# A change to a kernel

A Trainium2 kernel in raw Bass. Each change is traced through the code before it is run; then its result is given, and at the end why.

## The inputs

From the reference program:

~~~python
kernel_name = 'mk_adaln_d1_jaxref_r8_9a4510'
~~~

The reference program's inputs, by name, type and shape:

~~~text
L0_attn_x: float32 [8, 512, 128]
L0_attn_norm_w: float32 [128]
L0_attn_Wq: float32 [64, 128]
L0_attn_Wk: float32 [64, 128]
L0_attn_Wv: float32 [64, 128]
L0_attn_wi_w: float32 [1, 128]
L0_attn_wi_b: float32 [1]
L0_attn_wf_w: float32 [1, 128]
L0_attn_wf_b: float32 [1]
L0_attn_Wo: float32 [64, 128]
L0_attn_bo: float32 [64]
L0_attn_Wout: float32 [128, 64]
L0_ffn_Wr: float32 [128, 8]
L0_ffn_br: float32 [8]
L0_ffn_W1: float32 [8, 128, 256]
L0_ffn_b1: float32 [8, 256]
L0_ffn_W2: float32 [8, 256, 128]
L0_ffn_b2: float32 [8, 128]
L0_c: float32 [8, 128]
L0_wmod: float32 [128, 768]
~~~

## The kernel

This version passes the check below. Parts that the changes do not touch are left out, as marked.

~~~python
import concourse.bass as bass
from concourse import mybir
from contextlib import ExitStack
def adaln_mlstm_moe_kernel(
    nc: bass.Bass,
    x_in: bass.AP,
    norm_w: bass.AP,
    Wq: bass.AP,
    Wk: bass.AP,
    Wv: bass.AP,
    wi_w: bass.AP,
    wi_b: bass.AP,
    wf_w: bass.AP,
    wf_b: bass.AP,
    Wo: bass.AP,
    bo: bass.AP,
    Wout: bass.AP,
    Wr: bass.AP,
    br: bass.AP,
    W1: bass.AP,
    b1: bass.AP,
    W2: bass.AP,
# ... lines 23 to 26 left out
):
# ... lines 28 to 30 left out
    ALU = mybir.AluOpType
    ACT = mybir.ActivationFunctionType
    P = 128
    B, T, D = x_in.shape
    DH = Wq.shape[0]
    E = Wr.shape[1]
    FF = W1.shape[2]
    NT = T // P
    NU = FF // P
    N = E * NU
    LAG = 3
    NMOD = wmod.shape[1] // D
    LN_EPS, RMS_EPS = 1e-5, 1e-6
    SCALE = float(DH) ** -0.5
    FAR = 1e30
    NZ = DH + 2
    NS = DH + 1
    LO = 32
    GK = LO + E
    R_C, R_B1, R_WI, R_WF, R_NORM, R_END = 0, B, B + E * NU, B + E * NU + 1, B + E * NU + 2, B + E * NU + 3
    WIDTH = [T - P * j for j in range(NT)]
    START = [sum(WIDTH[:j]) for j in range(NT)]
    NW = sum(WIDTH)
    CONSTS = 8 + E
    POOL_STEPS = (1, 11, 12, 13, 14, 15)
    ctx = ExitStack()
    with ctx:
        def sb(name, shape, dt=fp32):
            return ctx.enter_context(nc.sbuf_tensor(name, shape, dt))
        def sem(name):
            return ctx.enter_context(nc.semaphore(name))
        ident = sb("ident", [P, P])
        ones = sb("ones", [P, P])
        tri = sb("tri", [P, P])
        far = sb("far", [P, P])
# ... lines 66 to 78 left out
        wr_sb = sb("wr_sb", [D, E])
# ... lines 80 to 103 left out
        gateT = sb("gateT", [GK, B * T], fp32r)
# ... lines 105 to 113 left out
        rms = sb("rms", [P, NT])
        rms2 = sb("rms2", [P, NT])
        rms_inv = sb("rms_inv", [P, NT])
        qT = sb("qT", [DH, T])
        kT = sb("kT", [DH, T])
        zg = sb("zg", [P, NT, 2])
        vs = sb("vs", [P, NT, NS])
        zo = sb("zo", [P, NT, DH])
        th = sb("th", [P, NT, DH])
        a_col = sb("a_col", [P, NT])
        m_row = sb("m_row", [1, T])
        mb = sb("mb", [P, NT, P])
        ew = sb("ew", [P, NW])
# ... lines 127 to 131 left out
        h2T = sb("h2T", [D, T])
        lg = sb("lg", [P, NT, E])
# ... lines 134 to 141 left out
        gates = sb("gates", [P, NT, E])
# ... lines 143 to 148 left out
        bank = [ctx.enter_context(nc.psum_tensor(f"bank{k}", [P, 512], fp32)) for k in range(8)]
        up_bank, gate_bank, y_bank = bank[0:2], bank[2:4], bank[4]
        bA, bB, bC = bank[5], bank[6], bank[7]
# ... lines 152 to 186 left out
        s_xn = [sem(f"s_xn{k}") for k in range(2)]
        s_xT = sem("s_xT")
# ... lines 189 to 193 left out
        s_mse = sem("s_mse")
        s_rms = sem("s_rms")
        s_rms2 = sem("s_rms2")
        s_ob = sem("s_ob")
        s_vz = sem("s_vz")
        s_z = sem("s_z")
        s_v = sem("s_v")
        s_zo = sem("s_zo")
        s_th = sem("s_th")
        s_F = sem("s_F")
        s_a = sem("s_a")
        s_aT = sem("s_aT")
        s_M = sem("s_M")
        s_Mb = sem("s_Mb")
        s_mask = sem("s_mask")
        s_E = sem("s_E")
        s_S = sem("s_S")
        s_P = sem("s_P")
# ... lines 212 to 220 left out
        s_h2 = sem("s_h2")
        s_h2hi = sem("s_h2hi")
        s_h2lo = sem("s_h2lo")
        s_lgp = sem("s_lgp")
        s_lg = sem("s_lg")
# ... lines 226 to 233 left out
        s_gates = sem("s_gates")
        s_gT = sem("s_gT")
        s_ghi = sem("s_ghi")
        s_glo = sem("s_glo")
# ... lines 238 to 240 left out
        s_hg = sem("s_hg")
# ... lines 242 to 251 left out
        out_v = out.rearrange("b (j p) d -> b p j d", p=P)
        def row(ap, b):
            return ap[:, bass.ds(b * T, T)]
        def bcast(ap, n):
            return ap.unsqueeze(2).to_broadcast([ap.shape[0], ap.shape[1], n])
        def wait_apart(eng, of, value):
            value = eng.to_reg(value)
            eng.wait_ge(s_const, CONSTS)
            eng.wait_ge(of, value)
        def los(n, by_pool):
            return sum(1 for m in range(n + 1) if (m % N in POOL_STEPS) == by_pool)
        def last_turns(body):
            body(B - 3, True, True, False, lambda n: True)
            body(B - 2, True, False, False, lambda n: True)
            body(B - 1, False, False, False, lambda n: n < N)
        @block.sync
        def _(sp):
            def load_x(b, n, of):
                sp.dma_start(x_all[:, b * T:(b + n) * T].rearrange("p (j d) -> p j d", j=n * NT),
                             x_v[b:b + n].rearrange("b p j d -> p b j d").rearrange("p b j d -> p (b j) d")).then_inc(of, 16)
# ... lines 272 to 276 left out
            load_x(1, 1, s_x_row1)
            sp.dma_start(wr_sb[:, :], Wr).then_inc(s_bc, 16)
            sp.dma_start(zb_bc[:, 0:1], wi_b.partition_broadcast(P)).then_inc(s_bc, 16)
            sp.dma_start(zb_bc[:, 1:2], wf_b.partition_broadcast(P)).then_inc(s_bc, 16)
# ... lines 281 to 285 left out
            sp.dma_start(b2_raw[0:E, :], b2).then_inc(s_b2, 16)
            sp.dma_start(b2_raw[LO:LO + E, :], b2).then_inc(s_b2, 16)
            load_x(2, B - 2, s_x_rest)
            with sp.Fori(0, B) as b:
                sp.wait_ge(s_o, b + 1)
                sp.dma_start(out_v[bass.ds(b, 1)].rearrange("b p j d -> p (b j) d"),
                             row(x_all, b).rearrange("p (j d) -> p j d", j=NT)).then_inc(s_out, 16)
            sp.wait_ge(s_out, 16 * B)
        @block.gpsimd
        def _(pool):
            g = nc.gpsimd
            g.memset(ident[:, :], 0.0).then_inc(s_pool, 1)
            g.memset(tri[:, :], 1.0).then_inc(s_pool, 1)
            g.memset(far[:, :], 0.0).then_inc(s_pool, 1)
            g.memset(sel, 0.0).then_inc(s_pool, 1)
            g.memset(minus_half[:, :], -0.5).then_inc(s_const, 1)
            pool.wait_ge(s_pool, 4)
            g.affine_select(out=ident[:, :], in_=ident[:, :], compare_op=ALU.not_equal, fill=1.0, base=0,
                            pattern=[[-1, P]], channel_multiplier=1).then_inc(s_const, 1)
            g.memset(ones[:, :], 1.0).then_inc(s_const, 1)
            g.memset(mean_col[:, :], 1.0 / D).then_inc(s_const, 1)
            g.memset(neg_row[:, :], -3e38).then_inc(s_const, 1)
# ... lines 308 to 313 left out
            g.affine_select(out=sel, in_=sel, compare_op=ALU.not_equal, fill=1.0, base=0,
                            pattern=[[-1, E], [0, P]], channel_multiplier=1).then_inc(s_pool, 1)
            pool.wait_ge(s_pool, 5)
            g.affine_select(out=sel, in_=sel, compare_op=ALU.not_equal, fill=1.0, base=-LO,
                            pattern=[[-1, E], [0, P]], channel_multiplier=1).then_inc(s_const, 1)
            pool.wait_ge(s_const, CONSTS)
            def norm(k, b):
                wait_apart(pool, s_mv[k], b + 1)
                g.tensor_scalar(var_eps[k][:, :], mv[k][:, :, 1], LN_EPS, None, ALU.add).then_inc(s_ve[k], 1)
                g.tensor_tensor(xc[k][:, :, :], row(x_all, b).rearrange("p (j d) -> p j d", j=NT),
                                bcast(mv[k][:, :, 0], D), ALU.subtract).then_inc(s_xc[k], 1)
                pool.wait_ge(s_ve[k], b + 1)
                g.tensor_tensor(rstd[k][:, :], var_eps[k][:, :], minus_half[:, :], ALU.pow).then_inc(s_rs[k], 1)
                pool.wait_ge(s_xc[k], b + 1)
                wait_apart(pool, s_rs[k], b + 1)
                g.tensor_tensor(xn[k][:, :, :], xc[k][:, :, :], bcast(rstd[k][:, :], D), ALU.mult).then_inc(s_xn[k], 1)
            def body(b, end, start, ahead, live):
                m1, m2 = b + 1, b + 2
                for t in range(LAG, N + LAG):
                    if t == 7 and end:
                        norm(1, m1)
                    if t == 8 and start:
                        pool.wait_ge(s_mse, m2 + 1)
                        g.tensor_tensor(rms[:, :], ms_eps[:, :], minus_half[:, :], ALU.pow).then_inc(s_rms, 1)
                    if t == 9 and ahead:
                        norm(0, b + 3)
                    if t == 10 and end:
                        pool.wait_ge(s_h2, m1 + 1)
                        pool.wait_ge(s_h2hi, m1 + 1)
                        g.tensor_tensor(row(h2_lo, m1), h2T[:, :], row(h2_hi, m1).bitcast(fp32), ALU.subtract).then_inc(s_h2lo, 1)
                    if live(t - 1) and (t - 1) % N in POOL_STEPS:
                        k = (t - 1) % 4
                        pool.wait_ge(s_hghi, b * N + t)
                        g.tensor_tensor(hg_lo[k][:, :], hg[k][:, :], hg_hi[k][:, :].bitcast(fp32), ALU.subtract).then_inc(s_lo_pool, 1)
            norm(0, 0)
            body(-2, False, True, True, lambda n: False)
            g.memset(gateT[:, :].bitcast(fp32), 0.0).then_inc(s_sel, 1)
            pool.wait_ge(s_whi, 1)
            g.tensor_tensor(w1_lo[:, :, :], w1_raw[:, :, :], w1_hi[:, :, :].bitcast(fp32), ALU.subtract).then_inc(s_wlo, 1)
            pool.wait_ge(s_whi, 2)
            g.tensor_tensor(w2_lo[:, :, :, :], w2_raw[:, :, :, :], w2_hi[:, :, :, :].bitcast(fp32), ALU.subtract).then_inc(s_wlo, 1)
            body(-1, True, True, True, lambda n: n >= N)
            with pool.Fori(0, B - 3) as b:
                body(b, True, True, True, lambda n: True)
            last_turns(body)
        @block.scalar
        def _(act):
            a = nc.scalar
            act.dma_start(small_rows[R_WF:R_NORM, :], wf_w).then_inc(s_small, 16)
            act.dma_start(small_rows[R_NORM:R_END, :], norm_w.rearrange("(a n) -> a n", a=1)).then_inc(s_small, 16)
            act.dma_start(qk_raw[0:DH, :], Wq).then_inc(s_wqkvo, 16)
            act.dma_start(qk_raw[DH:2 * DH, :], Wk).then_inc(s_wqkvo, 16)
            act.dma_start(vo_raw[0:DH, :], Wv).then_inc(s_wqkvo, 16)
            act.dma_start(vo_raw[DH:2 * DH, :], Wo).then_inc(s_wqkvo, 16)
            act.dma_start(wout_raw[:, :], Wout).then_inc(s_wqkvo, 16)
            act.wait_ge(s_cols, 1)
            a.activation(tanh_c[:, :], cols[:, R_C:R_C + B], ACT.Tanh, scale=0.5).then_inc(s_tanhc, 1)
            act.wait_ge(s_mods, 1)
            def weights(p, j):
                last = a.activation(ew[:, START[j]:START[j] + P], mb[:, j, :], ACT.Exp, bias=a_col[:, j:j + 1], scale=-1.0)
                if j < NT - 1:
                    last = a.activation(ew[:, START[j] + P:START[j] + WIDTH[j]], bB[:, P * (j + 1):T],
                                        ACT.Exp, bias=a_col[:, j:j + 1], scale=-1.0)
                last.then_inc(s_E, 1)
            def body(b, end, start, ahead, live, weights_hi=False):
                m1, m2 = b + 1, b + 2
                for t in range(LAG, N + LAG):
                    if t == N and end:
                        act.wait_ge(s_gT, m1 + 1)
                        a.activation(row(gateT, m1)[0:E, :], gate_bank[0][0:E, :], ACT.Copy).then_inc(s_ghi, 1)
                    if live(t):
                        n = t % N
                        act.wait_ge(s_up, b * N + (t + 1))
                        a.activation(hid[n % 4][:, :], up_bank[n % 2][:, :], ACT.Relu,
                                     bias=cols[:, R_B1 + n:R_B1 + n + 1]).then_inc(s_hid, 1)
                    if live(t - 1):
                        k = (t - 1) % 4
                        act.wait_ge(s_hg, b * N + t)
                        a.activation(hg_hi[k][:, :], hg[k][:, :], ACT.Copy).then_inc(s_hghi, 1)
                    if t == 4 and end:
                        act.wait_ge(s_hhT, m1 + 1)
                        a.activation(hhT[:, :], bB[0:DH, :], ACT.Copy).then_inc(s_hhc, 1)
                    if t == 5 and start:
                        act.wait_ge(s_xT, m2 + 1)
                        a.activation(hT[:, :], bA[:, :], ACT.Identity, bias=mods[:, 0, bass.ds(m2, 1)],
                                     scale=mods[:, 1, bass.ds(m2, 1)]).then_inc(s_hT, 1)
                    if t == 6 and start:
                        a.activation(sq[:, :], bA[:, :], ACT.Square, bias=mods[:, 0, bass.ds(m2, 1)],
                                     scale=mods[:, 1, bass.ds(m2, 1)]).then_inc(s_sq, 1)
                    if t == 7 and start:
                        act.wait_ge(s_qk, m2 + 1)
                        a.activation(qT[:, :], bB[0:DH, :], ACT.Copy)
                        a.activation(kT[:, :], bB[DH:2 * DH, :], ACT.Copy).then_inc(s_qkT, 1)
                        if weights_hi:
                            act.wait_ge(s_w1, 16)
                            a.activation(w1_hi[:, :, :], w1_raw[:, :, :], ACT.Copy).then_inc(s_whi, 1)
                            act.wait_ge(s_w2, 16)
                            a.activation(w2_hi[:, :, :, :], w2_raw[:, :, :, :], ACT.Copy).then_inc(s_whi, 1)
                    if t == 9 and end:
                        act.wait_ge(s_x2T, m1 + 1)
                        sh, sc = mods[:, 3, bass.ds(m1, 1)], mods[:, 4, bass.ds(m1, 1)]
                        a.activation(h2T[:, :], bC[:, :], ACT.Identity, bias=sh, scale=sc).then_inc(s_h2, 1)
                        a.activation(row(h2_hi, m1), bC[:, :], ACT.Identity, bias=sh, scale=sc).then_inc(s_h2hi, 1)
                    if t == 10 and start:
                        act.wait_ge(s_zo, m2 + 1)
                        a.activation(th[:, :, :], zo[:, :, :], ACT.Tanh, scale=0.5).then_inc(s_th, 1)
                    if t == 12 and end:
                        act.wait_ge(s_td, m1 + 1)
                        a.activation(top_e2[:, :], top_d[:, :], ACT.Exp).then_inc(s_te, 1)
                    if start and t in (14, 15, 16):
                        if t == 14:
                            act.wait_ge(s_mask, m2 + 1)
                        weights(m2, t - 14)
                        if t == 16:
                            weights(m2, 3)
                if live(N - 1):
                    act.wait_ge(s_dn, b * N + N)
                    a.activation(y_sb[:, :], y_bank[:, :], ACT.Copy, scale=mods[:, 5, bass.ds(b, 1)]).then_inc(s_ysb, 1)
            body(-2, False, True, True, lambda n: False, weights_hi=True)
            body(-1, True, True, True, lambda n: n >= N)
            with act.Fori(0, B - 3) as b:
                body(b, True, True, True, lambda n: True)
            last_turns(body)
        @block.vector
        def _(dve):
            v = nc.vector
            def norm_stats(k, b):
                for j in range(NT):
                    last = v.bn_stats(stats[k][:, j, :], x_all[:, bass.ds(b * T + j * P, P)])
                last.then_inc(s_st[k], 1)
            def norm_aggr(k, b):
                wait_apart(dve, s_st[k], b + 1)
                for j in range(NT):
                    last = v.bn_aggr(mv[k][:, j, :], stats[k][:, j, :])
                last.then_inc(s_mv[k], 1)
            dve.wait_ge(s_colsT, 1)
            v.tensor_copy(cols[:, :], bank[0][:, 0:R_END]).then_inc(s_cols, 1)
            dve.wait_ge(s_tanhc, 1)
            v.scalar_tensor_tensor(silu_c[:, :], tanh_c[:, :], 1.0, cols[:, R_C:R_C + B], ALU.add, ALU.mult).then_inc(s_silu, 1)
            dve.wait_ge(s_x0, 16)
            norm_stats(0, 0)
# ... lines 455 to 478 left out
            v.tensor_tensor(mods[:, 2, :], sign_g[:, 0, :], mag_g[:, 0, :], ALU.mult)
            v.tensor_tensor(mods[:, 5, :], sign_g[:, 1, :], mag_g[:, 1, :], ALU.mult).then_inc(s_dve0, 1)
            dve.wait_ge(s_const, CONSTS)
            v.tensor_copy(sel_r[:, :, :], sel).then_inc(s_sel, 1)
            def row_diag():
                dve.wait_ge(s_dve0, 3)
                v.tensor_tensor(diag_ga[:, :, :], ident[:, :].unsqueeze(1).to_broadcast([P, B, D]),
                                bcast(mods[:, 2, :], D), ALU.mult).then_inc(s_diag, 1)
            def row_weights():
                dve.wait_ge(s_gab, 1)
                for n in range(2):
                    v.scalar_tensor_tensor(wout_ga[:, 4 * n:4 * n + 4, :],
                                           bank[n][0:DH, :].rearrange("p (b d) -> p b d", b=4), 0.5,
                                           woutT[:, :].unsqueeze(1).to_broadcast([DH, 4, D]),
                                           ALU.mult, ALU.mult).then_inc(s_wga, 1)
            def b2_parts():
                v.memset(b2_hi[:, :].bitcast(fp32), 0.0)
                v.memset(b2_lo[:, :].bitcast(fp32), 0.0).then_inc(s_b2z, 1)
                dve.wait_ge(s_b2z, 1)
                dve.wait_ge(s_b2, 32)
                v.tensor_copy(b2_hi[0:E, :], b2_raw[0:E, :])
                v.tensor_copy(b2_hi[LO:LO + E, :], b2_raw[LO:LO + E, :]).then_inc(s_b2h, 1)
                dve.wait_ge(s_b2h, 1)
                v.tensor_tensor(b2_lo[0:E, :], b2_raw[0:E, :], b2_hi[0:E, :].bitcast(fp32), ALU.subtract).then_inc(s_b2l, 1)
            def scores_times_weights(m, j):
                src = (bC[:, 0:T], bA[:, 0:WIDTH[1]], bC[:, 0:WIDTH[2]], bA[:, WIDTH[1]:T])[j]
                dve.wait_ge(s_E, m * NT + (j + 1))
                dve.wait_ge(s_S, m * NT + (1, 3, 4, 3)[j])
                w = ew[:, START[j]:START[j] + WIDTH[j]]
                v.tensor_tensor(w, w, src, ALU.mult).then_inc(s_P, 1)
            def body(b, end, start, ahead, live, first=False):
                m1, m2 = b + 1, b + 2
                def middle(t):
                    if end:
                        if t == 3:
                            dve.wait_ge(s_den, m1 * 2 + 2)
                            v.reciprocal(rden[:, :], den[:, :]).then_inc(s_rd, 1)
                        if t == 6:
                            wait_apart(dve, s_x1, m1 + 1)
                            norm_stats(1, m1)
                        if t == 11:
                            dve.wait_ge(s_lgp, m1 + 1)
                            v.tensor_tensor(lg[:, :, :], bB[:, 0:NT * E].rearrange("p (j e) -> p j e", j=NT),
                                            br_bc[:, :].unsqueeze(1).to_broadcast([P, NT, E]), ALU.add).then_inc(s_lg, 1)
                        if t == 12:
                            dve.wait_ge(s_mx, m1 + 1)
                            v.tensor_tensor(top_d[:, :], mx[:, :, 1], mx[:, :, 0], ALU.subtract).then_inc(s_td, 1)
                            for j in range(NT):
                                last = v.max_index(ix[:, j, :], mx[:, j, :], lg[:, j, :])
                            last.then_inc(s_ix, 1)
                        if t == 13:
                            dve.wait_ge(s_te, m1 + 1)
                            v.tensor_scalar(top_s[:, :], top_e2[:, :], 1.0, None, ALU.add).then_inc(s_ts, 1)
                            dve.wait_ge(s_ix, m1 + 1)
                            v.tensor_tensor(gate_a[:, :, :], iota_b, ix[:, :, 0:1].to_broadcast([P, NT, E]), ALU.is_equal)
                            v.tensor_tensor(gate_b[:, :, :], iota_b, ix[:, :, 1:2].to_broadcast([P, NT, E]), ALU.is_equal)
                        if t == 14:
                            dve.wait_ge(s_g1, m1 + 1)
                            v.tensor_tensor(top_g[:, 1, :], top_g[:, 0, :], top_e2[:, :], ALU.mult).then_inc(s_g2, 1)
                            v.tensor_tensor(gate_a[:, :, :], gate_a[:, :, :], bcast(top_g[:, 0, :], E), ALU.mult)
                    if start:
                        if t == 9:
                            dve.wait_ge(s_rms, m2 + 1)
                            v.tensor_tensor(rms2[:, :], rms[:, :], rms[:, :], ALU.mult).then_inc(s_rms2, 1)
                            v.reciprocal(rms_inv[:, :], rms[:, :])
                            v.tensor_copy(vs[:, :, DH], rms[:, :])
                        if t == 10:
                            dve.wait_ge(s_vz, m2 + 1)
                            for j in range(NT):
                                last = v.scalar_tensor_tensor(zg[:, j, :], vz[:, j, DH:NZ], rms[:, j:j + 1],
                                                              zb_bc[:, :], ALU.mult, ALU.add)
                            last.then_inc(s_z, 1)
                        if t in (15, 16, 17):
                            scores_times_weights(m2, t - 15)
                    if ahead and t == 8:
                        norm_stats(0, b + 3)
                def after(t):
                    if end:
                        if t == 3:
                            dve.wait_ge(s_rd, m1 + 1)
                            v.tensor_tensor(hh[:, :, :], uh[:, :, :], bcast(rden[:, :], DH), ALU.mult).then_inc(s_hh, 1)
                        if t == 5:
                            dve.wait_ge(s_x1p, m1 + 1)
                            v.tensor_tensor(row(x_all, m1), row(x_all, m1), bC[:, :], ALU.add).then_inc(s_x1, 1)
                        if t == 6:
                            norm_aggr(1, m1)
                        if t == 11:
                            wait_apart(dve, s_lg, m1 + 1)
                            for j in range(NT):
                                last = v.max(mx[:, j, :], lg[:, j, :])
                            last.then_inc(s_mx, 1)
                        if t == 13:
                            dve.wait_ge(s_ts, m1 + 1)
                            v.reciprocal(top_g[:, 0, :], top_s[:, :]).then_inc(s_g1, 1)
                        if t == 14:
                            dve.wait_ge(s_g2, m1 + 1)
                            v.tensor_tensor(gate_b[:, :, :], gate_b[:, :, :], bcast(top_g[:, 1, :], E), ALU.mult).then_inc(s_gab2, 1)
                    if start:
                        if t == 7:
                            dve.wait_ge(s_ms, m2 + 1)
                            v.tensor_scalar(ms_eps[:, :], bA[:, 0:NT], RMS_EPS, None, ALU.add).then_inc(s_mse, 1)
                        if t == 9:
                            dve.wait_ge(s_ob, m2 + 1)
                            for j in range(NT):
                                last = v.scalar_tensor_tensor(zo[:, j, :], bB[:, j * DH:(j + 1) * DH], rms[:, j:j + 1],
                                                              bo_bc[:, :], ALU.mult, ALU.add)
                            last.then_inc(s_zo, 1)
                        if t == 10:
                            dve.wait_ge(s_rms2, m2 + 1)
                            v.tensor_tensor(vs[:, :, 0:DH], vz[:, :, 0:DH], bcast(rms2[:, :], DH), ALU.mult).then_inc(s_v, 1)
                        if t == 11:
                            dve.wait_ge(s_F, m2 + 1)
                            v.tensor_tensor(a_col[:, :], zg[:, :, 0], bA[:, F0:F0 + NT], ALU.subtract).then_inc(s_a, 1)
                        if t == 12:
                            dve.wait_ge(s_aT, m2 + 1)
                            v.tensor_tensor_scan(m_row[0:1, :], bA[0:1, :], neg_row[0:1, :], -3e38, ALU.max, ALU.max).then_inc(s_M, 1)
                        if t == 13:
                            dve.wait_ge(s_Mb, m2 + 1)
                            v.tensor_tensor(mb[:, :, :], bB[:, :].rearrange("p (j t) -> p j t", j=NT),
                                            far[:, :].unsqueeze(1).to_broadcast([P, NT, P]), ALU.add).then_inc(s_mask, 1)
                        if t == 17:
                            scores_times_weights(m2, 3)
                    if end and t == 14:
                        dve.wait_ge(s_gab2, m1 + 1)
                        v.tensor_tensor(gates[:, :, :], gate_a[:, :, :], gate_b[:, :, :], ALU.add).then_inc(s_gates, 1)
                    if ahead and t == 8:
                        norm_aggr(0, b + 3)
                for t in range(LAG, N + LAG):
                    if t == N and end:
                        dve.wait_ge(s_ghi, m1 + 1)
                        v.tensor_tensor(row(gateT, m1)[LO:LO + E, :], gate_bank[0][0:E, :],
                                        row(gateT, m1)[0:E, :].bitcast(fp32), ALU.subtract).then_inc(s_glo, 1)
                    if live(t):
                        n, k = t % N, t % 4
                        dve.wait_ge(s_gb, b * E + (t // NU + 1))
                        dve.wait_ge(s_hid, b * N + (t + 1))
                        v.tensor_tensor(hg[k][:, :], hid[k][:, :], gate_bank[n // NU % 2][:, :], ALU.mult).then_inc(s_hg, 1)
                    middle(t)
                    if live(t - 1) and (t - 1) % N not in POOL_STEPS:
                        k = (t - 1) % 4
                        dve.wait_ge(s_hghi, b * N + t)
                        v.tensor_tensor(hg_lo[k][:, :], hg[k][:, :], hg_hi[k][:, :].bitcast(fp32), ALU.subtract).then_inc(s_lo_dve, 1)
                    after(t)
                    if first and t == 6:
                        row_diag()
                    if first and t == 14:
                        row_weights()
                    if first and t == 10:
                        b2_parts()
                if start:
# ... lines 629 to 632 left out
                    dve.wait_ge(s_den, m2 * 2 + 1)
                    v.scalar_tensor_tensor(den[:, :], pv[:, :, DH], -1.0, den[:, :], ALU.mult, ALU.max).then_inc(s_den, 1)
                if live(N - 1):
                    dve.wait_ge(s_yT, b + 1)
                    v.tensor_tensor(row(x_all, b), row(x_all, b), bC[:, :], ALU.add).then_inc(s_o, 1)
            F0 = 8
            pv = bA[:, 0:NT * NS].rearrange("p (j n) -> p j n", j=NT)
# ... lines 640 to 650 left out
        def _(pe):
            t_ = nc.tensor
            pe.wait_ge(s_const, 2)
            pe.wait_ge(s_small, 80)
            t_.transpose(bank[0][:, 0:R_END], small_rows[:, :], ident[0:R_END, 0:R_END]).then_inc(s_colsT, 1)
            pe.wait_ge(s_wqkvo, 80)
            t_.transpose(bank[1][:, 0:2 * DH], qk_raw[:, :], ident[:, :])
            t_.transpose(bank[2][:, 0:2 * DH], vo_raw[:, :], ident[:, :])
            t_.transpose(bank[3][0:DH, 0:D], wout_raw[:, :], ident[:, :]).then_inc(s_wT, 1)
            pe.wait_ge(s_silu, 1)
            pe.wait_ge(s_wmod, 16)
# ... lines 662 to 666 left out
            def row_weights():
                pe.wait_ge(s_diag, 1)
                for n in range(2):
                    last = t_.matmul(bank[n][:, :], ones[:, :], diag_ga[:, 4 * n:4 * n + 4, :].rearrange("p b d -> p (b d)"),
                                     start=True, stop=True)
                last.then_inc(s_gab, 1)
            def scores(j, dst):
                t_.matmul(dst, kT[:, j * P:(j + 1) * P], qT[:, j * P:T], start=True, stop=True).then_inc(s_S, 1)
            def chain(b, end, start, t):
# ... lines 676 to 693 left out
                if start:
                    if t == 4:
                        pe.wait_ge(s_xn[0], m2 + 1)
                        if end:
                            pe.wait_ge(s_den, m1 * 2 + 2)
                        for j in range(NT):
                            last = t_.transpose(bA[:, j * P:(j + 1) * P], xn[0][:, j, :], ident[:, :])
                        last.then_inc(s_xT, 1)
                    if t == 6:
                        pe.wait_ge(s_hT, m2 + 1)
                        t_.matmul(bB[:, :], wqk[:, :], hT[:, :], start=True, stop=True).then_inc(s_qk, 1)
                    if t == 7:
                        pe.wait_ge(s_sq, m2 + 1)
# ... lines 707 to 718 left out
                if end:
                    if t == 9:
                        pe.wait_ge(s_xn[1], m1 + 1)
                        for j in range(NT):
                            last = t_.transpose(bC[:, j * P:(j + 1) * P], xn[1][:, j, :], ident[:, :])
                        last.then_inc(s_x2T, 1)
                    if t == 10:
                        pe.wait_ge(s_h2, m1 + 1)
                        if start:
                            pe.wait_ge(s_zo, m2 + 1)
                        for j in range(NT):
                            last = t_.matmul(bB[:, j * E:(j + 1) * E], h2T[:, j * P:(j + 1) * P], wr_sb[:, :], start=True, stop=True)
                        last.then_inc(s_lgp, 1)
                if start:
                    if t == 11:
                        pe.wait_ge(s_v, m2 + 1)
                        pe.wait_ge(s_z, m2 + 1)
                        F = bA[:, F0:F0 + NT]
                        t_.matmul(F, tri[:, :], zg[:, :, 1], start=True, stop=False, skip_group_check=True)
                        for k in range(1, NT):
                            last = t_.matmul(F[:, k:NT], ones[:, :], zg[:, 0:NT - k, 1], start=False, stop=k == NT - 1, skip_group_check=True)
                        last.then_inc(s_F, 1)
                    if t == 12:
                        pe.wait_ge(s_a, m2 + 1)
                        for j in range(NT):
                            last = t_.transpose(bA[0:1, j * P:(j + 1) * P], a_col[:, j:j + 1], ident[:, :])
                        last.then_inc(s_aT, 1)
                        if end:
                            pe.wait_ge(s_h2hi, m1 + 1)
                        scores(0, bC[:, 0:T])
                    if t == 13:
                        if end:
                            pe.wait_ge(s_lg, m1 + 1)
                        else:
                            pe.wait_ge(s_zo, m2 + 1)
                        pe.wait_ge(s_M, m2 + 1)
                        t_.matmul(bB[:, :], ones[0:1, :], m_row[0:1, :], start=True, stop=True).then_inc(s_Mb, 1)
                    if t == 14:
                        scores(1, bA[:, 0:WIDTH[1]])
                        scores(3, bA[:, WIDTH[1]:T])
                    if t == 16:
                        wait_apart(pe, s_P, m2 * NT + 1)
                        scores(2, bC[:, 0:WIDTH[2]])
                    if t == 18:
                        pe.wait_ge(s_P, m2 * NT + NT)
# ... lines 764 to 768 left out
            def body(b, end, start, ahead, live, first=False, opening=False):
                for t in range(LAG, N + LAG):
                    if live(t):
                        n = t % N
                        e, u = divmod(n, NU)
                        own = b if t < N else b + 1
                        if opening and t == N:
                            pe.wait_ge(s_wlo, 2)
                            pe.wait_ge(s_h2lo, 1)
                        if t == N and not opening:
                            wait_apart(pe, s_h2lo, own + 1)
                        if not (opening and t < N + 2):
                            pe.wait_ge(s_hid, b * N + (t - 1))
                        w_hi, w_lo = (w[:, e, u * P:(u + 1) * P] for w in (w1_hi, w1_lo))
                        hx, hl, dst = row(h2_hi, own), row(h2_lo, own), up_bank[n % 2][:, :]
                        t_.matmul(dst, w_hi, hx, start=True, stop=False)
                        t_.matmul(dst, w_lo, hx, start=False, stop=False)
                        t_.matmul(dst, w_hi, hl, start=False, stop=True).then_inc(s_up, 1)
                    if live(t - LAG):
                        n, k = (t - LAG) % N, (t - LAG) % 4
                        e, u = divmod(n, NU)
                        w_hi, w_lo = w2_hi[:, e, u, :], w2_lo[:, e, u, :]
                        pe.wait_ge(s_hghi, b * N + (n + 1))
                        t_.matmul(y_bank[:, :], w_hi, hg_hi[k][:, :], start=n == 0, stop=False)
                        t_.matmul(y_bank[:, :], w_lo, hg_hi[k][:, :], start=False, stop=False)
                        if n == 0:
                            t_.matmul(y_bank[:, :], b2_hi[:, :], row(gateT, b), start=False, stop=False)
                            t_.matmul(y_bank[:, :], b2_lo[:, :], row(gateT, b), start=False, stop=False)
                        if n in POOL_STEPS:
                            pe.wait_ge(s_lo_pool, b * los(N - 1, True) + los(n, True))
                        else:
                            pe.wait_ge(s_lo_dve, b * los(N - 1, False) + los(n, False))
                        t_.matmul(y_bank[:, :], w_hi, hg_lo[k][:, :], start=False, stop=n == N - 1).then_inc(s_dn, 1)
                    if live(t) and t % NU == 0:
                        own, e = (b, t // NU) if t < N else (b + 1, t // NU - E)
                        if t == N:
                            wait_apart(pe, s_glo, own + 1)
                        elif not (opening and t < N + 3):
                            wait_apart(pe, s_hg, b * N + (t - 2))
                        t_.matmul(gate_bank[e % 2][:, :], sel_r[:, e, :], row(gateT, own), start=True, stop=True).then_inc(s_gb, 1)
                    chain(b, end, start, t)
                    if t == N - 1 and end:
                        pe.wait_ge(s_gates, b + 2)
                        if live(N - 1):
                            wait_apart(pe, s_hg, b * N + (N - 2))
                        for k in range(NT):
                            last = t_.transpose(gate_bank[0][0:E, k * P:(k + 1) * P], gates[:, k, :], ident[:, :])
                        last.then_inc(s_gT, 1)
                    if first and t == 9:
                        row_weights()
                if live(N - 1):
                    pe.wait_ge(s_ysb, b + 1)
                    for k in range(NT):
                        last = t_.transpose(bC[:, k * P:(k + 1) * P], y_sb[:, k * P:(k + 1) * P], ident[:, :])
                    last.then_inc(s_yT, 1)
            F0 = 8
# ... lines 825 to 833 left out
_INS = ["L0_attn_x", "L0_attn_norm_w", "L0_attn_Wq", "L0_attn_Wk", "L0_attn_Wv", "L0_attn_wi_w", "L0_attn_wi_b",
        "L0_attn_wf_w", "L0_attn_wf_b", "L0_attn_Wo", "L0_attn_bo", "L0_attn_Wout", "L0_ffn_Wr", "L0_ffn_br",
        "L0_ffn_W1", "L0_ffn_b1", "L0_ffn_W2", "L0_ffn_b2", "L0_c", "L0_wmod"]
def kernel(**inputs):
# ... lines 838 to 843 left out
    for name in _INS:
        a = _np.ascontiguousarray(inputs[name])
        arrays[f"in_{name}_dram"] = a
        args.append(nc.dram_tensor(f"in_{name}_dram", a.shape, _mybir.dt.from_np(a.dtype), kind="ExternalInput").ap())
    shape = inputs["L0_attn_x"].shape
    args.append(nc.dram_tensor("out_0_dram", shape, _mybir.dt.float32, kind="ExternalOutput").ap())
# ... lines 850 to 853 left out
~~~

## The check

Each version is built for the chip and then run in the instruction-level simulator with its race detector on. The run must end, and the outputs must be finite and agree with the reference within bounds. A version can fail by a data race, a semaphore race, a deadlock, NaN or inf, wrong values, a read of memory that it has not written, or a refusal by the build. The simulator fills memory that was never written with NaN and refuses most reads of bytes that still belong to an earlier tile. The race detector takes semaphore waits and drains, with what follows from them, as order. Queue order serves between TensorE's matmuls and transposes, except in the row-tile case below; on another engine it does not order a compute instruction's write after an earlier compute instruction's read, whatever the distance. It also counts as data races, when nothing orders them, two engines on one PSUM bank and 32-partition quadrant, reads included; two matmuls from different row tiles of one tiling mode into one bank and quadrant; and two Pool instructions in which different Q7 cores both read or both write the same 16 partitions, the cores being counted from each operand's start partition. A wait on an engine's compute instruction covers its earlier compute instructions. Most reads of SBUF or PSUM bytes last written under another tensor's name are refused, padding included.

## Change 1, to the kernel above

~~~diff
--- before.py
+++ after.py
@@ -52,7 +52,7 @@
     START = [sum(WIDTH[:j]) for j in range(NT)]
     NW = sum(WIDTH)
     CONSTS = 8 + E
-    POOL_STEPS = (1, 11, 12, 13, 14, 15)
+    POOL_STEPS = (1, 8, 9, 10, 11, 12, 13, 14, 15)
     ctx = ExitStack()
     with ctx:
         def sb(name, shape, dt=fp32):
@@ -117,6 +117,7 @@
         qT = sb("qT", [DH, T])
         kT = sb("kT", [DH, T])
         zg = sb("zg", [P, NT, 2])
+        zp = sb("zp", [P, NT - 1])
         vs = sb("vs", [P, NT, NS])
         zo = sb("zo", [P, NT, DH])
         th = sb("th", [P, NT, DH])
@@ -197,6 +198,7 @@
         s_ob = sem("s_ob")
         s_vz = sem("s_vz")
         s_z = sem("s_z")
+        s_zp = sem("s_zp")
         s_v = sem("s_v")
         s_zo = sem("s_zo")
         s_th = sem("s_th")
@@ -317,7 +319,7 @@
             g.affine_select(out=sel, in_=sel, compare_op=ALU.not_equal, fill=1.0, base=-LO,
                             pattern=[[-1, E], [0, P]], channel_multiplier=1).then_inc(s_const, 1)
             pool.wait_ge(s_const, CONSTS)
-            def norm(k, b):
+            def norm(k, b, first=False):
                 wait_apart(pool, s_mv[k], b + 1)
                 g.tensor_scalar(var_eps[k][:, :], mv[k][:, :, 1], LN_EPS, None, ALU.add).then_inc(s_ve[k], 1)
                 g.tensor_tensor(xc[k][:, :, :], row(x_all, b).rearrange("p (j d) -> p j d", j=NT),
@@ -325,6 +327,8 @@
                 pool.wait_ge(s_ve[k], b + 1)
                 g.tensor_tensor(rstd[k][:, :], var_eps[k][:, :], minus_half[:, :], ALU.pow).then_inc(s_rs[k], 1)
                 pool.wait_ge(s_xc[k], b + 1)
+                if k == 0 and not first:
+                    wait_apart(pool, s_xT, b)
                 wait_apart(pool, s_rs[k], b + 1)
                 g.tensor_tensor(xn[k][:, :, :], xc[k][:, :, :], bcast(rstd[k][:, :], D), ALU.mult).then_inc(s_xn[k], 1)
             def body(b, end, start, ahead, live):
@@ -335,7 +339,7 @@
                     if t == 8 and start:
                         pool.wait_ge(s_mse, m2 + 1)
                         g.tensor_tensor(rms[:, :], ms_eps[:, :], minus_half[:, :], ALU.pow).then_inc(s_rms, 1)
-                    if t == 9 and ahead:
+                    if t == 5 and ahead:
                         norm(0, b + 3)
                     if t == 10 and end:
                         pool.wait_ge(s_h2, m1 + 1)
@@ -345,7 +349,7 @@
                         k = (t - 1) % 4
                         pool.wait_ge(s_hghi, b * N + t)
                         g.tensor_tensor(hg_lo[k][:, :], hg[k][:, :], hg_hi[k][:, :].bitcast(fp32), ALU.subtract).then_inc(s_lo_pool, 1)
-            norm(0, 0)
+            norm(0, 0, first=True)
             body(-2, False, True, True, lambda n: False)
             g.memset(gateT[:, :].bitcast(fp32), 0.0).then_inc(s_sel, 1)
             pool.wait_ge(s_whi, 1)
@@ -378,14 +382,14 @@
             def body(b, end, start, ahead, live, weights_hi=False):
                 m1, m2 = b + 1, b + 2
                 for t in range(LAG, N + LAG):
-                    if t == N and end:
-                        act.wait_ge(s_gT, m1 + 1)
-                        a.activation(row(gateT, m1)[0:E, :], gate_bank[0][0:E, :], ACT.Copy).then_inc(s_ghi, 1)
                     if live(t):
                         n = t % N
                         act.wait_ge(s_up, b * N + (t + 1))
                         a.activation(hid[n % 4][:, :], up_bank[n % 2][:, :], ACT.Relu,
                                      bias=cols[:, R_B1 + n:R_B1 + n + 1]).then_inc(s_hid, 1)
+                    if t == N - 1 and end:
+                        act.wait_ge(s_gT, m1 + 1)
+                        a.activation(row(gateT, m1)[0:E, :], gate_bank[0][0:E, :], ACT.Copy).then_inc(s_ghi, 1)
                     if live(t - 1):
                         k = (t - 1) % 4
                         act.wait_ge(s_hg, b * N + t)
@@ -423,9 +427,9 @@
                     if start and t in (14, 15, 16):
                         if t == 14:
                             act.wait_ge(s_mask, m2 + 1)
-                        weights(m2, t - 14)
                         if t == 16:
                             weights(m2, 3)
+                        weights(m2, t - 14)
                 if live(N - 1):
                     act.wait_ge(s_dn, b * N + N)
                     a.activation(y_sb[:, :], y_bank[:, :], ACT.Copy, scale=mods[:, 5, bass.ds(b, 1)]).then_inc(s_ysb, 1)
@@ -502,7 +506,7 @@
                 v.tensor_tensor(b2_lo[0:E, :], b2_raw[0:E, :], b2_hi[0:E, :].bitcast(fp32), ALU.subtract).then_inc(s_b2l, 1)
             def scores_times_weights(m, j):
                 src = (bC[:, 0:T], bA[:, 0:WIDTH[1]], bC[:, 0:WIDTH[2]], bA[:, WIDTH[1]:T])[j]
-                dve.wait_ge(s_E, m * NT + (j + 1))
+                dve.wait_ge(s_E, m * NT + (1, 2, 4, 3)[j])
                 dve.wait_ge(s_S, m * NT + (1, 3, 4, 3)[j])
                 w = ew[:, START[j]:START[j] + WIDTH[j]]
                 v.tensor_tensor(w, w, src, ALU.mult).then_inc(s_P, 1)
@@ -518,7 +522,7 @@
                             norm_stats(1, m1)
                         if t == 11:
                             dve.wait_ge(s_lgp, m1 + 1)
-                            v.tensor_tensor(lg[:, :, :], bB[:, 0:NT * E].rearrange("p (j e) -> p j e", j=NT),
+                            v.tensor_tensor(lg[:, :, :], bC[:, 0:NT * E].rearrange("p (j e) -> p j e", j=NT),
                                             br_bc[:, :].unsqueeze(1).to_broadcast([P, NT, E]), ALU.add).then_inc(s_lg, 1)
                         if t == 12:
                             dve.wait_ge(s_mx, m1 + 1)
@@ -548,9 +552,11 @@
                                 last = v.scalar_tensor_tensor(zg[:, j, :], vz[:, j, DH:NZ], rms[:, j:j + 1],
                                                               zb_bc[:, :], ALU.mult, ALU.add)
                             last.then_inc(s_z, 1)
-                        if t in (15, 16, 17):
+                            wait_apart(dve, s_z, m2 + 1)
+                            v.tensor_tensor_scan(zp[:, :], ones[:, 0:NT - 1], zg[:, 0:NT - 1, 1], 0.0, ALU.mult, ALU.add).then_inc(s_zp, 1)
+                        if t in (15, 17):
                             scores_times_weights(m2, t - 15)
-                    if ahead and t == 8:
+                    if ahead and t == 4:
                         norm_stats(0, b + 3)
                 def after(t):
                     if end:
@@ -596,23 +602,27 @@
                             dve.wait_ge(s_Mb, m2 + 1)
                             v.tensor_tensor(mb[:, :, :], bB[:, :].rearrange("p (j t) -> p j t", j=NT),
                                             far[:, :].unsqueeze(1).to_broadcast([P, NT, P]), ALU.add).then_inc(s_mask, 1)
-                        if t == 17:
+                        if t == 15:
+                            scores_times_weights(m2, 1)
+                        if t == 16:
                             scores_times_weights(m2, 3)
                     if end and t == 14:
                         dve.wait_ge(s_gab2, m1 + 1)
                         v.tensor_tensor(gates[:, :, :], gate_a[:, :, :], gate_b[:, :, :], ALU.add).then_inc(s_gates, 1)
-                    if ahead and t == 8:
+                    if ahead and t == 4:
+                        if first:
+                            dve.wait_ge(s_xn[0], 1)
                         norm_aggr(0, b + 3)
                 for t in range(LAG, N + LAG):
-                    if t == N and end:
-                        dve.wait_ge(s_ghi, m1 + 1)
-                        v.tensor_tensor(row(gateT, m1)[LO:LO + E, :], gate_bank[0][0:E, :],
-                                        row(gateT, m1)[0:E, :].bitcast(fp32), ALU.subtract).then_inc(s_glo, 1)
                     if live(t):
                         n, k = t % N, t % 4
                         dve.wait_ge(s_gb, b * E + (t // NU + 1))
                         dve.wait_ge(s_hid, b * N + (t + 1))
                         v.tensor_tensor(hg[k][:, :], hid[k][:, :], gate_bank[n // NU % 2][:, :], ALU.mult).then_inc(s_hg, 1)
+                    if t == N - 1 and end:
+                        dve.wait_ge(s_ghi, m1 + 1)
+                        v.tensor_tensor(row(gateT, m1)[LO:LO + E, :], gate_bank[0][0:E, :],
+                                        row(gateT, m1)[0:E, :].bitcast(fp32), ALU.subtract).then_inc(s_glo, 1)
                     middle(t)
                     if live(t - 1) and (t - 1) % N not in POOL_STEPS:
                         k = (t - 1) % 4
@@ -723,11 +733,9 @@
                             last = t_.transpose(bC[:, j * P:(j + 1) * P], xn[1][:, j, :], ident[:, :])
                         last.then_inc(s_x2T, 1)
                     if t == 10:
-                        pe.wait_ge(s_h2, m1 + 1)
-                        if start:
-                            pe.wait_ge(s_zo, m2 + 1)
-                        for j in range(NT):
-                            last = t_.matmul(bB[:, j * E:(j + 1) * E], h2T[:, j * P:(j + 1) * P], wr_sb[:, :], start=True, stop=True)
+                        pe.wait_ge(s_h2hi, m1 + 1)
+                        for j in range(NT):
+                            last = t_.matmul(bC[:, j * E:(j + 1) * E], h2T[:, j * P:(j + 1) * P], wr_sb[:, :], start=True, stop=True)
                         last.then_inc(s_lgp, 1)
                 if start:
                     if t == 11:
@@ -735,22 +743,18 @@
                         pe.wait_ge(s_z, m2 + 1)
                         F = bA[:, F0:F0 + NT]
                         t_.matmul(F, tri[:, :], zg[:, :, 1], start=True, stop=False, skip_group_check=True)
-                        for k in range(1, NT):
-                            last = t_.matmul(F[:, k:NT], ones[:, :], zg[:, 0:NT - k, 1], start=False, stop=k == NT - 1, skip_group_check=True)
-                        last.then_inc(s_F, 1)
+                        pe.wait_ge(s_zp, m2 + 1)
+                        t_.matmul(F[:, 1:NT], ones[:, :], zp[:, :], start=False, stop=True, skip_group_check=True).then_inc(s_F, 1)
                     if t == 12:
                         pe.wait_ge(s_a, m2 + 1)
                         for j in range(NT):
                             last = t_.transpose(bA[0:1, j * P:(j + 1) * P], a_col[:, j:j + 1], ident[:, :])
                         last.then_inc(s_aT, 1)
                         if end:
-                            pe.wait_ge(s_h2hi, m1 + 1)
+                            pe.wait_ge(s_lg, m1 + 1)
                         scores(0, bC[:, 0:T])
                     if t == 13:
-                        if end:
-                            pe.wait_ge(s_lg, m1 + 1)
-                        else:
-                            pe.wait_ge(s_zo, m2 + 1)
+                        pe.wait_ge(s_zo, m2 + 1)
                         pe.wait_ge(s_M, m2 + 1)
                         t_.matmul(bB[:, :], ones[0:1, :], m_row[0:1, :], start=True, stop=True).then_inc(s_Mb, 1)
                     if t == 14:
@@ -784,6 +788,13 @@
                         t_.matmul(dst, w_hi, hx, start=True, stop=False)
                         t_.matmul(dst, w_lo, hx, start=False, stop=False)
                         t_.matmul(dst, w_hi, hl, start=False, stop=True).then_inc(s_up, 1)
+                    if t == N - 1 and end:
+                        pe.wait_ge(s_gates, b + 2)
+                        if live(N - 1):
+                            wait_apart(pe, s_hg, b * N + (N - 2))
+                        for k in range(NT):
+                            last = t_.transpose(gate_bank[0][0:E, k * P:(k + 1) * P], gates[:, k, :], ident[:, :])
+                        last.then_inc(s_gT, 1)
                     if live(t - LAG):
                         n, k = (t - LAG) % N, (t - LAG) % 4
                         e, u = divmod(n, NU)
@@ -807,13 +818,6 @@
                             wait_apart(pe, s_hg, b * N + (t - 2))
                         t_.matmul(gate_bank[e % 2][:, :], sel_r[:, e, :], row(gateT, own), start=True, stop=True).then_inc(s_gb, 1)
                     chain(b, end, start, t)
-                    if t == N - 1 and end:
-                        pe.wait_ge(s_gates, b + 2)
-                        if live(N - 1):
-                            wait_apart(pe, s_hg, b * N + (N - 2))
-                        for k in range(NT):
-                            last = t_.transpose(gate_bank[0][0:E, k * P:(k + 1) * P], gates[:, k, :], ident[:, :])
-                        last.then_inc(s_gT, 1)
                     if first and t == 9:
                         row_weights()
                 if live(N - 1):
~~~

### Trace

**Step 1. The hunks in order.**
- `POOL_STEPS` gains 8, 9 and 10, which decides who writes `hg_lo[k]` and the counts on `s_lo_pool` / `s_lo_dve`.
- New `zp` [P, NT-1] and `s_zp`.
- Pool `norm` for k == 0 waits `s_xT >= b` except on the first call. `norm(0, b+3)` moves from t == 9 to t == 5.
- ACT: the `s_ghi` copy moves from t == N to t == N-1, after Relu. `weights` order becomes 0, 1, 3, 2.
- DVE: `s_E` thresholds become (1, 2, 4, 3). Logits are read from bC. A scan writes `zp`. Products run 0, 1, 3, 2. Stats/aggr of set 0 move to t == 4, with an `s_xn[0]` wait if `first`. The `s_glo` subtract moves to t == N-1.
- PE: logits go to bC after `s_h2hi`. F takes two matmuls. `s_lg` is waited before scores(0), and `s_zo` always at t == 13. The gate transposes move ahead of the down matmuls.

**Step 2. Sizes.** bank width 512 gives T = 512 and NT = 4. The `4 * n:4 * n + 4` slices over n = 0, 1 give B = 8. `v.max` over E with N = 16 (steps to 15, chain to t = 18) fits E = 8, NU = 2. t runs 3..18. `zp` is 12 bytes per partition.

**Step 3. Do the Pool counts stay consistent?** `los` derives from `POOL_STEPS` on both sides. Pool steps per item are 1, 8..15, so 9. For n = 8 PE waits `9b + 2`. Step 1 of item b was done at t = 18 of turn b-1, step 8 at t = 9 of turn b. In turn -1, t = 18 gives item 0's step 1. The counts agree.

**Step 4. `hg_lo[k]` reuse across engines.** Step n overwrites what down(n-4) read. Pool waits `s_hghi`, behind it `s_hg`, `s_hid`, `s_up` of step n. up(n) is issued at t = n, after down(n-4) at t = n-1, and the Trainium skill's TensorE page states that matmuls complete in program order. PE had waited for lo(n-4) there, so `hg` and `hg_hi` reads by Pool are covered as well. Closed for step 8 after DVE's step 4 and for the next item's step 2 after Pool's step 14.

**Step 5. Early `norm(0, b+3)`: can `xn[0]` be overwritten while PE reads it?** Turn b transposes item b+2 at t = 4 and brings `s_xT` to b+3. `wait_apart(pool, s_xT, b)` with argument b+3 waits exactly that. Turn -2 waits `s_xT >= 1`, from item 0.

**Step 6. `xc[0]`, `rstd[0]`, `mv[0]`.** Pool queue order does not cover a write after a read. Pool first waits `s_mv[0] >= b+4`. Before that aggr, DVE in turn b-1 at t = 9 waited `s_rms >= b+2`; Pool issues that increment at t = 8, now after norm(0, b+2) at t = 5. A wait covers earlier instructions, so xn(b+2), its `xc` and `rstd` reads and the `mv` read are known done. In turn -2 no such wait exists, and `dve.wait_ge(s_xn[0], 1)` supplies it.

**Step 7. `stats[0]` in turn -2.** `norm_stats(0, 1)` in `middle(4)` precedes that `s_xn` wait and overwrites what aggr(0,0) read. The aggr(0,0) call and the DVE body calls are in left-out lines. The preamble goes on to multiply `sign_g` by `mag_g` with the `s_dve0` chain, reaching 3 by `row_diag`; whether its wait follows aggr(0,0) is not printed. Later turns close it by `s_rms`. This remains a residual risk. The row-1 load wait is likewise unprinted, but no such wait appears in the printed body between t = 4 and 8.

**Step 8. Deadlock at Pool t = 5?** PE t = 4 needs `s_den` from the preceding turn's end and `xn[0]` made a turn earlier. down(1) needs Pool's step 1, issued in the preceding turn. Nothing points back to Pool t = 5. In turn -2, norm(0,0) depends only on constants and aggr(0,0).

**Step 9. Scan value and legality.** With multiply then add and initial 0, `zp` = z0, z0+z1, z0+z1+z2. Formerly F[j] received ones·z(j-k) for k = 1..j, the same sums. The bits over F[1:4] are set by the first matmul, so the second adds. `ones` and `zg` both start at partition 0; `wait_apart` covers `ones` and `s_z` covers `zg`. `zp` is fully written before PE passes `s_zp`. Its next write comes after DVE waited `s_F`. The indentation puts the scan after the j loop, so one increment per item.

**Step 10. Logits in bC.** x2T in bC is read by two ACT activations; `s_h2hi`, on the second, covers both, and `h2T` too. DVE reads bC at t = 11 after `s_lgp`. scores(0) then waits `s_lg >= m1+1`. Without `start` (turn B-2), the next bC write is yT; PE has passed `s_gates`, later than the lg read. Could `vz` live in bC? x2T at t = 9 would already have overwritten it before the DVE read at t = 10.

**Step 11. bB at t = 13.** Its earlier reader, the `zo` product, is covered by the unconditional `s_zo`; logits no longer live there.

**Step 12. Gate transposes at t = 15.** `gate_bank[0]` held expert 6, steps 12 and 13. `s_hg >= 16b + 14` covers them; steps 14 and 15 read bank 1. ACT waits `s_gT`, DVE waits `s_ghi`, and PE's expert 0 write at t = 16 waits `s_glo`. All three accesses to that bank are serial.

**Step 13. Cycle at t = 15?** PE issues up(15), then waits for gates, made in DVE `after(14)`. ACT does Relu(15) before `s_gT`; DVE does hg(15) before `s_ghi`. DVE's 14 needs ACT 14 and PE 13 or 14 work only. In turn -1 only the `s_gates` wait applies. No cycle.

**Step 14. Reordered weights.** `s_E` counts 1, 2, 3, 4 for j = 0, 1, 3, 2, matching (1, 2, 4, 3)[j]. `s_S` counts scores 0, 1, 3, 2, matching (1, 3, 4, 3)[j]. DVE takes 0 and 1 at t = 15, 3 at t = 16, 2 at t = 17. `s_P >= 4m+1` still means product 0 has released bC for scores(2), and t = 18 waits for all four. DVE's j = 1 at t = 15 needs ACT weights(1), behind hg(14), already issued. j = 3 at t = 16 needs ACT work behind hg(15). No loop forms.

**Step 15. Weighing.** No printed access is left unordered, and counts and values match. The riskiest new access is the earlier Pool write of `xn[0]`, closed by `wait_apart(pool, s_xT, b)`, with `s_rms` and the first-turn `s_xn[0]` wait covering its companions. The first stats overwrite in the partly unseen preamble is the remaining doubt. The forecast is a pass.

Verdict before the run: it passes the check (chance of passing: 85 in 100).

### Result

The version passed the check.

## Why change 1 passed

A near version failed with a data race:

~~~text
RaceCondition: Single-core race (core 0)
WRITE(mv0) without proper synchronization with prior op READ(mv0) which is Pool instruction #27, but this WRITE is only synchronized with Pool instructions through #26.
Prior Instruction I-128 :  PL TensorScalarPtr wait:S[s_mv0]>=R[Pool_val_1_124] out=[dt.float32@var_eps0_set:[[4, 128], [1, 4]]] in=[dt.float32@mv0_set+1:[[8, 128], [2, 4]], 0.00001] op0=AluOpType.add reverse0=False op1=AluOpType.bypass reverse1=False apply_transpose=False is_tensor_scalar_addr=False is_scalar_tensor_tensor=False is_tensor_tensor_scan=False negate_second_output=False  update:S[s_ve0]++1
[cut]
~~~

From that version to this one:

~~~diff
--- before.py
+++ after.py
@@ -611,4 +611,6 @@
                         v.tensor_tensor(gates[:, :, :], gate_a[:, :, :], gate_b[:, :, :], ALU.add).then_inc(s_gates, 1)
                     if ahead and t == 4:
+                        if first:
+                            dve.wait_ge(s_xn[0], 1)
                         norm_aggr(0, b + 3)
                 for t in range(LAG, N + LAG):
~~~

The easiest place to break was the early statistics for item 1. In turn -2, `norm_aggr(0, b + 3)` now runs at t == 4 and overwrites `mv[0]`, which Pool's `norm(0, 0)` reads for `var_eps` and `xc`. `dve.wait_ge(s_xn[0], 1)` under `if first:` keeps it right. That increment sits on the last instruction of `norm(0, 0)`, and the check states that a wait on an engine's compute instruction covers its earlier compute instructions.

The near version lacks only those two lines. Its message names the `mv0` write against Pool #27, the `tensor_scalar` add into `var_eps0`, with order only through #26. The item is likely 0, since the differing wait acts only in the first turn.

At the old place, t == 8, DVE had already passed `s_ms` at t == 7. That wait follows the squares, which read `bA` after the transposes of `xn[0]`, so it carried the order; part of that chain is left out. Later turns need no new wait: DVE waits `s_rms` at t == 9, and Pool now issues that increment at t == 8, after `norm` at t == 5.

The deciding rule, that the write needs a wait covering the other engine's read, comes from the check and the message.

On a chip. No chip run of this version is shown, and a pass in the simulator leaves that open.

The trace in hindsight. The forecast was right. Step 6 decided it: it named the `mv` read, found no covering wait in turn -2, and credited `dve.wait_ge(s_xn[0], 1)`, which the near run confirms. Step 15 ranked the `xn[0]` write as riskiest, while the near version broke on `mv[0]`, which it listed among the companions. Step 7 rested on the left-out preamble, where `norm_aggr(0, 0)` is called; the pass settles in the simulator that overwriting `stats[0]` and loading row 1 were ordered. Step 6's remark on turn -2 also leaned on that preamble, and the near message bears it out for `mv[0]`.

To carry over. When a producer's stage is moved earlier in a software pipeline, check the first turn separately: find which wait before the old place covered the other engine's read of the reused buffer, and whether one still precedes the new place.
